# A change to a kernel

A Trainium2 kernel in raw Bass. Each change is traced through the code before it is run; then its result is given, and at the end why.

## The inputs

From the reference program:

~~~python
kernel_name = 'mk_decoder_postln_d4_seqx_r8_6d6d22'
~~~

The reference program's inputs, by name, type and shape:

~~~text
x: float32 [4, 512, 128]
ctx_1024: float32 [4, 154, 128]
mask_BxS2_if1: int32 [4, 154]
mask_BxSxS2_ik0: int32 [4, 512, 154]
mask_BxS2_bk0: bool [4, 154]
L0_attn_Wq: float32 [128, 128]
L0_attn_Wk: float32 [128, 128]
L0_attn_Wv: float32 [128, 128]
L0_xattn_w_q: float32 [128, 128]
L0_xattn_w_k: float32 [128, 128]
L0_xattn_w_v: float32 [128, 128]
L0_xattn_w_o: float32 [128, 128]
L0_ffn_gate_weight: float32 [16, 128]
L0_ffn_e_bias: float32 [16]
L0_ffn_gate_proj: float32 [16, 64, 128]
L0_ffn_up_proj: float32 [16, 64, 128]
L0_ffn_down_proj: float32 [16, 128, 64]
L1_attn_q_proj_weight: float32 [128, 128]
L1_attn_k_proj_weight: float32 [128, 128]
L1_attn_v_proj_weight: float32 [128, 128]
L1_attn_o_proj_weight: float32 [128, 128]
L1_xattn_Wq: float32 [128, 128]
L1_xattn_Wkv: float32 [16, 128]
L1_xattn_Wc: float32 [128, 128]
L1_ffn_ln_g: float32 [128]
L1_ffn_ln_b: float32 [128]
L1_ffn_attn_w: float32 [128, 128]
L1_ffn_attn_b: float32 [128]
L1_ffn_gate_w: float32 [128, 8]
L1_ffn_w1: float32 [8, 128, 512]
L1_ffn_b1: float32 [8, 512]
L1_ffn_w2: float32 [8, 512, 128]
L1_ffn_b2: float32 [8, 128]
L1_ffn_next_w: float32 [128, 128]
L1_ffn_next_b: float32 [128]
L2_attn_wq1: float32 [16, 128, 8]
L2_attn_wk1: float32 [16, 128, 8]
L2_attn_wq2: float32 [16, 128, 8]
L2_attn_wk2: float32 [16, 128, 8]
L2_attn_wv: float32 [16, 128, 8]
L2_attn_ln_gamma: float32 [128]
L2_attn_ln_beta: float32 [128]
L2_attn_lamb: float32 []
L2_xattn_W_kv: float32 [128, 256]
L2_xattn_b_kv: float32 [256]
L2_xattn_W_q: float32 [128, 128]
L2_xattn_b_q: float32 [128]
L2_xattn_W_o: float32 [128, 128]
L2_xattn_b_o: float32 [128]
L2_ffn_gate_w: float32 [128, 64]
L2_ffn_shared_gate_w: float32 [128, 1]
L2_ffn_shared_gate_up_w: float32 [128, 512]
L2_ffn_shared_down_w: float32 [256, 128]
L2_ffn_expert_gate_up_w: float32 [64, 128, 128]
L2_ffn_expert_down_w: float32 [64, 64, 128]
L3_attn_Wqkv: float32 [384, 128]
L3_attn_bqkv: float32 [384]
L3_attn_Wproj: float32 [128, 128]
L3_attn_bproj: float32 [128]
L3_attn_scale: float32 []
L3_xattn_ln_x_g: float32 [128]
L3_xattn_ln_x_b: float32 [128]
L3_xattn_ln_l_g: float32 [128]
L3_xattn_ln_l_b: float32 [128]
L3_xattn_q_gamma: float32 [64]
L3_xattn_k_gamma: float32 [64]
L3_xattn_W_q: float32 [128, 128]
L3_xattn_W_kv: float32 [128, 256]
L3_xattn_W_out: float32 [128, 128]
L3_xattn_b_out: float32 [128]
L3_ffn_Wqkv: float32 [6, 128, 3072]
L3_ffn_q_scale: float32 [6, 64]
L3_ffn_k_scale: float32 [6, 64]
L3_ffn_Wo: float32 [6, 1024, 128]
L3_ffn_ln_g: float32 [6, 128]
L3_ffn_ln_b: float32 [6, 128]
L3_ffn_W1: float32 [6, 128, 682]
L3_ffn_b1: float32 [6, 682]
L3_ffn_W2: float32 [6, 341, 128]
L3_ffn_b2: float32 [6, 128]
~~~

## The kernel

This version passes the check below. Parts that the changes do not touch are left out, as marked.

~~~python
from contextlib import ExitStack
import concourse.bass as bass
from concourse import mybir
F32 = mybir.dt.float32
BF16 = mybir.dt.bfloat16
I32 = mybir.dt.int32
U32 = mybir.dt.uint32
ALU = mybir.AluOpType
ACT = mybir.ActivationFunctionType
AX = mybir.AxisListType
P = 128
B, S, D = 4, 512, 128
CTX = 154
T = B * S
QT = S // P
NT = T // P
# ... lines 17 to 28 left out
def ds(start, size):
    return bass.ds(start, size)
_USED = {}
def room(nc, stack):
    def sbuf(name, shape, dtype=F32):
        _USED[name] = n = _USED.get(name, 0) + 1
        return stack.enter_context(nc.sbuf_tensor(f"{name}_{n}", shape, dtype))
    return sbuf
def signals(nc, stack, *names):
    handles = {}
    for name in (*names, "held"):
        _USED[name] = n = _USED.get(name, 0) + 1
        handles[name] = stack.enter_context(nc.semaphore(f"{name}_{n}"))
    return handles
# ... lines 43 to 48 left out
def hold(engine, s, sem, value):
    engine.wait_ge(sem, value)
    engine.sem_inc(s["held"], 1)
class Chain:
    def __init__(self, engine, sem, before=0):
        self.engine, self.sem, self.before, self.n = engine, sem, before, 0
    def step(self, instruction):
        self.n += 1
        instruction.then_inc(self.sem, 1)
        self.engine.wait_ge(self.sem, self.before + self.n)
class Chip:
    pass
def open_chip(nc, stack):
    g = Chip()
    sbuf = room(nc, stack)
    g.x = sbuf("x_tokens", [P, NT, D])
    g.xT = sbuf("x_transposed", [P, T])
# ... lines 66 to 83 left out
    g.banks = stack.enter_context(nc.psum_tensor("banks", [P, 8, S], F32))
    g.bank = [g.banks[:, i, :] for i in range(8)]
    return g
def load_chip(nc, g, io):
    with ExitStack() as stack:
        s = signals(nc, stack, "loaded", "cast_done", "filled", "cleared", "patterns_done", "columns_ready",
                    "columns_stored")
        with nc.Block() as block:
            @block.tensor
            def _(pe):
                pe.wait_ge(g.cast_loaded, 112)
                pe.wait_ge(s["filled"], 1)
# ... lines 96 to 100 left out
            def _(sp):
                sp.dma_start(g.x[:, :, :], io["x"].rearrange("b (t p) d -> p (b t) d", p=P)).then_inc(s["loaded"], 16)
                sp.dma_start(g.xT[:, :], io["xT"]).then_inc(s["loaded"], 16)
# ... lines 104 to 115 left out
            def _(dve):
                nc.vector.memset(g.ones_bf[:, :], 1.0).then_inc(s["filled"], 1)
                nc.vector.memset(g.power[:, :], -0.5).then_inc(s["filled"], 1)
                nc.vector.memset(g.zero[:, :], 0.0).then_inc(s["filled"], 1)
                nc.vector.memset(g.ones[:, :], 1.0).then_inc(s["filled"], 1)
# ... lines 121 to 128 left out
            def _(act):
                act.wait_ge(s["filled"], 4)
                nc.scalar.activation(g.warm[:, :], g.zero[:, :], ACT.Exp).then_inc(s["filled"], 1)
        clear(nc, s)
def finish(nc, g, source, y, w_out=None, bias_row=None):
    with ExitStack() as stack:
        sbuf = room(nc, stack)
        yT = sbuf("fin_yT", [P, 2, S])
# ... lines 137 to 147 left out
        with nc.Block() as block:
# ... lines 149 to 208 left out
            def _(act):
# ... lines 210 to 219 left out
                if source == "heads":
                    for b in range(B):
# ... lines 222 to 224 left out
                        nc.scalar.activation(yT[:, b % 2, :], g.bank[b % 2][:, :], ACT.Copy).then_inc(s["yT_evacuated"], 1)
# ... lines 226 to 247 left out
    def __init__(self, w, context, parts, bias=None):
        self.w, self.context, self.parts, self.bias = w, context, parts, bias
# ... lines 250 to 254 left out
        sbuf = room(nc, stack)
        nk = CTX if values.context else S
        whole = g.ctxT if values.context else g.xT
# ... lines 258 to 338 left out
def attend(nc, g, q_parts, k_parts, rows, out, context, causal=False, key_bias=None, mask=None):
# ... lines 340 to 343 left out
    C = n_kt
# ... lines 345 to 349 left out
    RING = 4
    QUAD = PAIRS // 2
    with ExitStack() as stack:
        sbuf = room(nc, stack)
# ... lines 354 to 374 left out
        def after(engine, name, count):
            if not isinstance(count, int) or count > 0:
                engine.wait_ge(s[name], count)
        def pairs_of(slot, engine):
            slot(0, 0, 0)
            with engine.Fori(0, B - 1) as b:
                for a in range(1, PAIRS):
                    slot(b * PAIRS + a, b, a)
                slot(b * PAIRS + PAIRS, b + 1, 0)
            for a in range(1, PAIRS):
                slot((B - 1) * PAIRS + a, B - 1, a)
# ... lines 386 to 453 left out
        def pe_turned(pe, n, ring, k):
# ... lines 455 to 458 left out
            for e in range(2):
# ... lines 460 to 462 left out
                nc.tensor.matmul(t_bank[e][:, q0:S], k_stack[ring][rows_e, k0:k0 + P], q_stack[ring][rows_e, q0:S],
                                 start=plain, stop=True, skip_group_check=True).then_inc(s["turned_ready"], 1)
# ... lines 465 to 528 left out
        def pool_rows(pool, b, a, u, quad):
            hold(pool, s, s["values_done"], quad * C + C)
            nc.gpsimd.tensor_copy(pair_rows[u][:, :, :, 0:DH + 1],
                                  tile_rows[:, ds(b * n_kt, n_kt), ds(a * 2, 2), :]).then_inc(s["rows_copied"], 1)
# ... lines 533 to 544 left out
        with nc.Block() as block:
# ... lines 546 to 557 left out
            def _(pe):
# ... lines 559 to 581 left out
                pe.sem_inc(s["max_turned"], 2)
                pe.sem_inc(s["values_done"], C)
                pe.sem_inc(s["heads_ready"], 1)
                pe.wait_ge(s["filled"], fills)
# ... lines 586 to 604 left out
            def _(act):
# ... lines 606 to 619 left out
                act.sem_inc(s["exp_done"], 4)
                act.sem_inc(s["headsT_copied"], 1)
# ... lines 622 to 627 left out
            def _(pool):
                pool.wait_ge(s["filled"], fills)
# ... lines 630 to 640 left out
            def _(dve):
# ... lines 642 to 651 left out
                dve.sem_inc(s["max_done"], 4)
                dve.sem_inc(s["out_done"], 1)
                for buffer in cleared:
                    nc.vector.memset(buffer[:, :], 0.0).then_inc(s["filled"], 1)
                for buffer in pair_rows:
                    nc.vector.memset(buffer[:, :, :, :], 0.0).then_inc(s["filled"], 1)
                dve.wait_ge(s["filled"], fills)
# ... lines 659 to 668 left out
def load(nc, g, copies, ones=(), zeros=()):
    with ExitStack() as stack:
        s = signals(nc, stack, "loaded", "filled")
        with nc.Block() as block:
# ... lines 673 to 678 left out
            def _(dve):
                for buffers, value in ((ones, 1.0), (zeros, 0.0)):
                    for dst in buffers:
                        nc.vector.memset(dst, value).then_inc(s["filled"], 1)
# ... lines 683 to 687 left out
        sbuf = room(nc, stack)
# ... lines 689 to 712 left out
        sbuf = room(nc, stack)
# ... lines 714 to 725 left out
        sbuf = room(nc, stack)
# ... lines 727 to 754 left out
def count_best_rows(nc, g, w_q, iota, ones_column, key_bias, taken):
    with ExitStack() as stack:
        sbuf = room(nc, stack)
# ... lines 758 to 764 left out
        with nc.Block() as block:
            @block.tensor
            def _(pe):
                with pe.Fori(0, B) as b:
# ... lines 769 to 771 left out
                    for t in range(QT):
                        nc.tensor.matmul(g.bank[1 + t][:, 0:CTX], qT[:, t * P:(t + 1) * P],
                                         g.ctxT[:, ds(b * CTX, CTX)], start=True, stop=True).then_inc(s["scores_ready"], 1)
# ... lines 775 to 812 left out
def differential_attention_2(nc, g, io):
    with ExitStack() as stack:
        sbuf = room(nc, stack)
        w = {n: sbuf(f"w_{n}", [P, D]) for n in ("q1", "k1", "q2", "k2", "v")}
        parts = {n: sbuf(f"{n}_parts", [P, 3, T], BF16) for n in ("q1", "k1", "q2", "k2")}
# ... lines 818 to 828 left out
def differ(nc, g, out, gamma, beta, lamb):
    with ExitStack() as stack:
        sbuf = room(nc, stack)
# ... lines 832 to 837 left out
        with nc.Block() as block:
            @block.gpsimd
            def _(pool):
                with pool.Fori(0, B) as b:
# ... lines 842 to 846 left out
            def _(dve):
# ... lines 848 to 853 left out
                with dve.Fori(0, B) as b:
                    here = ds(b * QT, QT)
# ... lines 856 to 877 left out
def context_attention_2(nc, g, io):
    with ExitStack() as stack:
        sbuf = room(nc, stack)
# ... lines 881 to 894 left out
        with ExitStack() as inner:
            s = signals(nc, inner, "masked")
# ... lines 897 to 907 left out
def spread_experts(nc, g, combine, n_experts, parts):
    with ExitStack() as stack:
        sbuf = room(nc, stack)
        split = sbuf("split", [P, 3, NT, n_experts], BF16)
        left = sbuf("split_left", [P, NT, n_experts])
        s = signals(nc, stack, "split_done", "turned", "stored")
        with nc.Block() as block:
# ... lines 915 to 922 left out
            def _(pe):
                pe.wait_ge(s["split_done"], 4)
                for n in range(3 * B):
# ... lines 926 to 928 left out
                    for t in range(QT):
                        ins = nc.tensor.matmul(g.bank[n % 4][0:n_experts, t * P:(t + 1) * P],
# ... lines 931 to 934 left out
            def _(act):
                for n in range(3 * B):
                    j, b = n % 3, n // 3
                    act.wait_ge(s["turned"], n + 1)
                    nc.scalar.activation(parts[0:n_experts, j, b * S:(b + 1) * S], g.bank[n % 4][0:n_experts, :],
                                         ACT.Copy).then_inc(s["stored"], 1)
        clear(nc, s)
def router_logits(nc, g, w, n_out, logits):
    with ExitStack() as stack:
        s = signals(nc, stack, "ready", "stored")
        with nc.Block() as block:
            @block.tensor
            def _(pe):
                for t in range(NT):
                    ins = nc.tensor.matmul(g.bank[t // QT][:, (t % QT) * P:(t % QT) * P + n_out],
                                           g.xT[:, t * P:(t + 1) * P], w[:, 0:n_out], start=True, stop=True)
# ... lines 951 to 959 left out
def choose_top(nc, step, choice, n_experts, k, top, buf):
    v = choice[:, :, 0:n_experts]
    def wide(x):
        return x.unsqueeze(2).to_broadcast([P, NT, n_experts])
    for t in range(NT):
        step(nc.vector.max(top[:, t, :], choice[:, t, 0:n_experts]))
    least = wide(top[:, :, k - 1])
    step(nc.vector.tensor_tensor(buf.above[:, :, :], v, least, ALU.is_gt))
    step(nc.vector.tensor_tensor(buf.equal[:, :, :], v, least, ALU.is_equal))
    step(nc.vector.tensor_reduce(buf.count[:, :], buf.above[:, :, :], AX.X, ALU.add))
    step(nc.vector.tensor_scalar(buf.count[:, :], buf.count[:, :], -1.0, float(k), ALU.mult, ALU.add))
    step(nc.vector.tensor_tensor_scan(buf.order[:, :, :].rearrange("p t e -> p (t e)"),
                                      buf.goes_on[:, :, :].rearrange("p t e -> p (t e)"),
                                      buf.equal[:, :, :].rearrange("p t e -> p (t e)"), 0.0, ALU.mult, ALU.add))
    step(nc.vector.tensor_tensor(buf.order[:, :, :], buf.order[:, :, :], wide(buf.count[:, :]), ALU.is_le))
    step(nc.vector.tensor_tensor(buf.order[:, :, :], buf.order[:, :, :], buf.equal[:, :, :], ALU.mult))
    step(nc.vector.tensor_tensor(buf.chosen[:, :, :], buf.order[:, :, :], buf.above[:, :, :], ALU.add))
class TopBuffers:
    def __init__(self, sbuf, n_experts):
        self.above = sbuf("top_above", [P, NT, n_experts])
        self.equal = sbuf("top_equal", [P, NT, n_experts])
        self.order = sbuf("top_order", [P, NT, n_experts])
        self.chosen = sbuf("top_chosen", [P, NT, n_experts])
        self.goes_on = sbuf("top_goes_on", [P, NT, n_experts])
# ... lines 984 to 1066 stand in the diff
            @block.vector
            def _(dve):
# ... lines 1069 to 1083 stand in the diff
def grouped_experts_0(nc, g, io):
    E, G, K = 16, 4, 4
    with ExitStack() as stack:
        sbuf = room(nc, stack)
        yT = sbuf("yT", [P, T])
        parts = sbuf("combine_parts", [E, 3, T], BF16)
        select = sbuf("expert_select", [E, E // 2 * P], BF16)
        with ExitStack() as inner:
            sbuf = room(nc, inner)
            w, bias, choose_f = sbuf("router_w", [P, E]), sbuf("router_bias", [P, E]), sbuf("select_f", [E, E // 2 * P])
            logits, scores = sbuf("router_logits", [P, NT, E]), sbuf("router_scores", [P, NT, E])
            choice = sbuf("router_choice", [P, NT, E])
            pair, best2 = sbuf("pair_sum", [P, NT, G]), sbuf("best_two", [P, NT, G])
            wins, rank = sbuf("group_wins", [P, NT]), sbuf("group_rank", [P, NT, G])
            top = sbuf("top8", [P, NT, 8])
            total = sbuf("total", [P, NT])
            buf = TopBuffers(sbuf, E)
            load(nc, g, [(w[:, :], io["L0_ffn_gate_weight"]), (bias[:, :], io["L0_ffn_e_bias"]),
                         (choose_f[:, :], io["c_select16"]), (buf.goes_on[:, :, :], io["c_goes_on16"])])
            router_logits(nc, g, w, E, logits)
            s = signals(nc, inner, "exp_done", "routed")
            with nc.Block() as block:
# ... lines 1106 to 1109 left out
                def _(dve):
                    step = Chain(dve, s["routed"]).step
                    tt, ts = nc.vector.tensor_tensor, nc.vector.tensor_scalar
                    step(nc.vector.tensor_copy(select[:, :], choose_f[:, :]))
# ... lines 1114 to 1137 left out
                    step(nc.vector.tensor_reduce(total[:, :], scores[:, :, :], AX.X, ALU.add))
                    step(ts(total[:, :], total[:, :], 1e-20, None, ALU.add))
                    step(nc.vector.reciprocal(total[:, :], total[:, :]))
                    step(tt(scores[:, :, :], scores[:, :, :], total[:, :].unsqueeze(2).to_broadcast([P, NT, E]), ALU.mult))
            clear(nc, s)
            spread_experts(nc, g, scores, E, parts)
        experts(nc, g, io["L0_ffn_pairs"], E // 2, E, parts, select, yT)
        finish(nc, g, "transposed", yT)
def limited_experts_2(nc, g, io):
    E, K, CAPACITY = 64, 8, 64
    C = E + 1
    n_pairs = E // 2 + 2
    with ExitStack() as stack:
        sbuf = room(nc, stack)
        yT = sbuf("yT", [P, T])
        parts = sbuf("combine_parts", [C, 3, T], BF16)
        select = sbuf("expert_select", [C, n_pairs * P], BF16)
        with ExitStack() as inner:
            sbuf = room(nc, inner)
            w, choose_f = sbuf("router_w", [P, C]), sbuf("select_f", [C, n_pairs * P])
            logits, combine = sbuf("router_logits", [P, NT, C]), sbuf("combine", [P, NT, C])
            probs = sbuf("router_probs", [P, NT, E])
            most, total = sbuf("router_most", [P, NT]), sbuf("total", [P, NT])
# ... lines 1161 to 1170 left out
            s = signals(nc, inner, "shifted", "exp_done", "routed", "chosen_done", "counted")
            with nc.Block() as block:
# ... lines 1173 to 1178 left out
                def _(pe):
                    pe.wait_ge(s["chosen_done"], 1)
                    for t in range(NT):
                        dst = g.bank[t // 8][:, (t % 8) * E:(t % 8 + 1) * E]
                        nc.tensor.matmul(dst, before[:, :], chosen[:, t, :], start=True, stop=False,
                                         skip_group_check=True)
                        ins = nc.tensor.matmul(dst, all_ones[:, :], running[:, t, :], start=False, stop=True,
                                               skip_group_check=True)
                    ins.then_inc(s["counted"], 1)
                @block.vector
                def _(dve):
# ... lines 1190 to 1193 left out
                    step(nc.vector.tensor_copy(select[:, :], choose_f[:, :]))
# ... lines 1195 to 1200 left out
                    step(nc.vector.tensor_reduce(total[:, :], probs[:, :, :], AX.X, ALU.add))
                    step(nc.vector.reciprocal(total[:, :], total[:, :]))
                    step(tt(probs[:, :, :], probs[:, :, :], wide(total[:, :]), ALU.mult))
# ... lines 1204 to 1208 left out
                    dve.sem_inc(s["chosen_done"], 1)
                    step(tt(probs[:, :, :], probs[:, :, :], buf.chosen[:, :, :], ALU.mult))
                    step(nc.vector.tensor_reduce(total[:, :], probs[:, :, :], AX.X, ALU.add))
                    step(nc.vector.reciprocal(total[:, :], total[:, :]))
                    step(tt(probs[:, :, :], probs[:, :, :], wide(total[:, :]), ALU.mult))
# ... lines 1214 to 1221 left out
            spread_experts(nc, g, combine, C, parts)
        experts(nc, g, io["L2_ffn_pairs"], n_pairs, C, parts, select, yT)
        finish(nc, g, "transposed", yT)
def fixed_experts_1(nc, g, io):
    E, F = 8, 4
    PACK = 2 * F * P + F + 1
    with ExitStack() as stack:
        sbuf = room(nc, stack)
# ... lines 1230 to 1234 left out
        with ExitStack() as inner:
# ... lines 1236 to 1243 left out
            with nc.Block() as block:
# ... lines 1245 to 1256 left out
                def _(dve):
                    with dve.Fori(0, B // 2) as i:
                        for u in range(2):
                            b = i * 2 + u
                            nc.vector.tensor_copy(z[:, u], g.x[:, ds(b * QT, QT), :]).then_inc(s["z_done"], 1)
# ... lines 1262 to 1307 left out
        with ExitStack() as inner:
            sbuf = room(nc, inner)
            w = [sbuf(f"fixed_w{u}", [P, PACK]) for u in range(2)]
            hidden = [sbuf(f"fixed_h{u}", [P, F, 2 * P]) for u in range(2)]
# ... lines 1312 to 1315 left out
            w_loaded = (s["w_loaded0"], s["w_loaded1"])
            x_view = xaT[:, :].rearrange("p (m n) -> p m n", m=2)
            o_view = outT[:, :].rearrange("p (m n) -> p m n", m=2)
            with nc.Block() as block:
                @block.sync
                def _(sp):
                    with sp.Fori(0, E // 2) as i:
                        for u in range(2):
                            sp.wait_ge(s["y_done"], i * 2 + u + 1)
                            sp.dma_start(w[u][:, :], io["L1_ffn_experts"][ds(i * 2 + u, 1), :, :].rearrange(
                                "e p n -> p (e n)")).then_inc(w_loaded[u], 16)
                @block.tensor
                def _(pe):
                    with pe.Fori(0, E // 2) as i:
                        for u in range(2):
                            e = i * 2 + u
                            pe.wait_ge(w_loaded[u], i * 16 + 16)
# ... lines 1333 to 1347 left out
                        for u in range(2):
                            e = i * 2 + u
                            pe.wait_ge(s["y_done"], e + 3)
# ... lines 1351 to 1354 left out
                def _(act):
                    act.sem_inc(s["h_done"], 8)
                    act.sem_inc(s["y_done"], 2)
                    nc.scalar.activation(scrap[:, :], g.zero[:, :], ACT.Gelu).then_inc(s["warmed"], 1)
                    with act.Fori(0, E // 2) as i:
# ... lines 1360 to 1367 left out
                        for u in range(2):
                            e = i * 2 + u
                            act.wait_ge(s["y_ready"], e + 1)
                            nc.scalar.activation(y[u][:, :], g.bank[4 + u][:, 0:256], ACT.Identity,
                                                 bias=w[u][:, PACK - 1:PACK]).then_inc(s["y_done"], 1)
# ... lines 1373 to 1378 left out
                    act.wait_ge(s["warmed"], 1)
                    nc.scalar.activation(scrap[:, :], g.zero[:, :], ACT.Exp).then_inc(s["warmed"], 1)
            clear(nc, s)
        finish(nc, g, "transposed", outT)
def linear_attention_3(nc, g, io):
    SMALL = 1e-3
    with ExitStack() as stack:
        sbuf = room(nc, stack)
# ... lines 1387 to 1402 left out
        with nc.Block() as block:
            @block.tensor
            def _(pe):
                with pe.Fori(0, B) as b:
# ... lines 1407 to 1413 left out
                    pe.wait_ge(s["y_done"], b * 2 + 2)
# ... lines 1415 to 1417 left out
            def _(act):
                act.sem_inc(s["out_done"], 1)
# ... lines 1420 to 1427 left out
            def _(dve):
                dve.sem_inc(s["lin_done"], 3)
                with dve.Fori(0, B) as b:
# ... lines 1431 to 1453 left out
                    nc.vector.tensor_tensor(kv[:, :], feat[0][:, :], kv_sum[:, :], ALU.mult).then_inc(s["y_done"], 1)
                    dve.wait_ge(s["y_done"], b * 2 + 1)
                    nc.vector.tensor_tensor(y[:, :], kv[:, :], above[:, :], ALU.mult).then_inc(s["y_done"], 1)
        clear(nc, s)
        finish(nc, g, "transposed", outT)
def sparse_or_soft_attention_0(nc, g, io):
    with ExitStack() as stack:
        sbuf = room(nc, stack)
# ... lines 1462 to 1465 left out
        with ExitStack() as inner:
# ... lines 1467 to 1469 left out
            with nc.Block() as block:
                @block.vector
                def _(dve):
# ... lines 1473 to 1475 left out
                    dve.wait_ge(s["total"], 1)
# ... lines 1477 to 1480 left out
                def _(pe):
                    pe.wait_ge(s["summed"], 2)
                    nc.tensor.matmul(g.bank[0][:, 0:1], all_ones[:, :], absolute[:, :], start=True,
                                     stop=True).then_inc(s["total"], 1)
# ... lines 1485 to 1502 left out
def sorted_attention(nc, g, w, flag, no_flag, y):
    steps = list(sorting_steps())
    with ExitStack() as stack:
        sbuf = room(nc, stack)
# ... lines 1507 to 1521 left out
        with nc.Block() as block:
            @block.gpsimd
            def _(pool):
                with pool.Fori(0, B // 2) as i:
                    for u in range(2):
                        nc.gpsimd.tensor_copy(src[u][:, :], g.xT[:, ds((i * 2 + u) * S, S)]).then_inc(s["src_copied"], 1)
# ... lines 1528 to 1575 left out
            def _(act):
# ... lines 1577 to 1608 left out
                act.sem_inc(s["qk_copied"], 1)
                act.sem_inc(s["v_copied"], 1)
                act.sem_inc(s["scores_copied"], 2)
                act.sem_inc(s["turned_copied"], 2)
                act.sem_inc(s["y_copied"], 1)
                act.sem_inc(s["y_ready"], 2)
# ... lines 1615 to 1621 left out
            def _(dve):
                def sort(b, u, step, chain):
                    src_buf, dst = scores[u], buf_a
                    for size, mirrored in steps:
                        half = size // 2
# ... lines 1627 to 1633 left out
                        nc.vector.tensor_tensor(o[:, :, 0:half], low, high_back, ALU.max).then_inc(s["chain"], 1)
                        nc.vector.tensor_tensor(o[:, :, half:size], low_back, high, ALU.min).then_inc(s["chain"], 1)
# ... lines 1636 to 1639 left out
                nc.vector.memset(ones[:, :], 1.0).then_inc(s["filled"], 1)
                dve.wait_ge(s["filled"], 1)
                dve.sem_inc(s["soft_scaled"], 1)
                dve.sem_inc(s["turned"], 1)
# ... lines 1644 to 1683 left out
def latent_attention_3(nc, g, io):
    HEADS, WIDE = 2, 64
# ... lines 1686 to 1689 left out
        sbuf = room(nc, stack)
# ... lines 1691 to 1700 left out
def latent_projections(nc, g, io, qT, kT, v, bias_columns, bias_rows, w_out, b_out):
    HEADS, WIDE = 2, 64
# ... lines 1703 to 1705 left out
        sbuf = room(nc, stack)
# ... lines 1707 to 1924 left out
def latent_heads(nc, g, qT, kT, v, bias_columns, bias_rows, headsT):
    HEADS, WIDE = 2, 64
    TILES = QT + 2
    RING = 4
    LAST = TILES - 1
    narrow = CTX - P
    with ExitStack() as stack:
        sbuf = room(nc, stack)
# ... lines 1933 to 1948 left out
        def half(e):
# ... lines 1950 to 1952 left out
        with nc.Block() as block:
            @block.tensor
            def _(pe):
# ... lines 1956 to 1978 left out
                def turned(b, k):
# ... lines 1980 to 1987 left out
                    for e in range(HEADS):
                        nc.tensor.matmul(g.bank[4 + e][:, :], kT[b][half(e), k * P:(k + 1) * P], qT[b][half(e), :],
                                         start=False, stop=True, skip_group_check=True).then_inc(s["turned_ready"], 1)
# ... lines 1991 to 2008 left out
                pe.wait_ge(s["filled"], fills)
# ... lines 2010 to 2027 left out
            def _(act):
# ... lines 2029 to 2053 left out
                act.wait_ge(s["filled"], fills)
# ... lines 2055 to 2064 left out
            def _(pool):
                def add(b, k):
# ... lines 2067 to 2069 left out
                    for e in range(HEADS):
                        total = totals[b % 2][e]
# ... lines 2072 to 2076 left out
                def split(b):
# ... lines 2078 to 2080 left out
                    parts = max_parts[:, :, :, :].rearrange("p q e i -> p e q i")
                    nc.gpsimd.tensor_copy(parts[:, :, :, 0], minus_max[:, :, :]).then_inc(s["first_done"], 1)
                    pool.wait_ge(s["first_done"], b + 1)
                    nc.gpsimd.tensor_tensor(left[:, :, :], minus_max[:, :, :], parts[:, :, :, 0], ALU.subtract).then_inc(s["left_done"], 1)
                    pool.wait_ge(s["left_done"], b + 1)
                    nc.gpsimd.tensor_copy(parts[:, :, :, 1], left[:, :, :]).then_inc(s["second_done"], 1)
                    pool.wait_ge(s["second_done"], b + 1)
                    nc.gpsimd.tensor_tensor(parts[:, :, :, 2], left[:, :, :], parts[:, :, :, 1], ALU.subtract).then_inc(s["third_done"], 1)
                pool.wait_ge(s["filled"], fills)
# ... lines 2090 to 2096 left out
            def _(dve):
# ... lines 2098 to 2113 left out
                nc.vector.memset(ones[:, :], 1.0).then_inc(s["filled"], 1)
                nc.vector.memset(ones_bf[:, :], 1.0).then_inc(s["filled"], 1)
                nc.vector.memset(max_parts[:, :, :, :], 0.0).then_inc(s["filled"], 1)
                for e in range(HEADS):
                    nc.vector.memset(last_probs[e][:, :], 0.0).then_inc(s["filled"], 1)
# ... lines 2119 to 2128 left out
def local_attention_layers_3(nc, g, io):
    LAYERS, HEADS, WIDE = 6, 16, 64
    HP = HEADS * WIDE // P
# ... lines 2132 to 2137 left out
    half = WIDE // 2
# ... lines 2139 to 2145 left out
    with ExitStack() as stack:
        sbuf = room(nc, stack)
        yT = sbuf("loc_yT", [P, T])
# ... lines 2149 to 2200 left out
        def when(engine, name, count):
            if not isinstance(count, int) or count > 0:
                engine.wait_ge(s[name], count)
# ... lines 2204 to 2212 left out
        with nc.Block() as block:
            @block.sync
            def _(sp):
# ... lines 2216 to 2224 left out
                def whole_layer(layer, following, u):
# ... lines 2226 to 2229 left out
                    sp.dma_start(w_o[:, :], io["L3_ffn_Wo"][ds(layer, 1)]).then_inc(s["o_loaded"], 16)
# ... lines 2231 to 2233 left out
                    sp.dma_start(pack[:, :], io["L3_ffn_pack"][ds(layer, 1)]).then_inc(s["pack_loaded"], 16)
# ... lines 2235 to 2315 left out
            def _(pe):
# ... lines 2317 to 2346 left out
                def turned(n, u):
                    when(pe, "heads_done", n)
                    pe.wait_ge(s["rows_copied"], n + 1)
                    for h in range(2):
                        nc.tensor.matmul(g.bank[4 + h][:, 0:SPAN], adder_of[h][:, :], adder[:, :],
                                         start=True, stop=False, skip_group_check=True)
                    for j in (*range(NB), -1):
                        for r in range(2):
                            for i, cols, qs in blocks(r):
# ... lines 2356 to 2358 left out
                                for h in range(2):
                                    rows = slice(h * WIDE, (h + 1) * WIDE)
                                    ins = nc.tensor.matmul(g.bank[4 + h][r * BLOCK:(r + 1) * BLOCK, cols],
                                                           kT[u][rows, key:key + BLOCK],
                                                           qT[u][rows, r * HALF + qs.start:r * HALF + qs.stop],
                                                           start=False, stop=(j == -1), skip_group_check=True)
                    ins.then_inc(s["turned_ready"], 1)
                def direct(m, u):
# ... lines 2367 to 2371 left out
                    for h in range(2):
                        nc.tensor.matmul(g.bank[2 + h][:, 0:SPAN], g.ident_bf[:, :], band_direct[:, :, :],
                                         start=True, stop=False, skip_group_check=True)
                    for t in range(QT):
                        for e in range(2):
                            first = (2 * t + e) * BLOCK
                            for h in range(2):
                                rows = slice(h * WIDE, (h + 1) * WIDE)
                                ins = nc.tensor.matmul(g.bank[2 + h][e * BLOCK:(e + 1) * BLOCK, t * SEEN:(t + 1) * SEEN],
                                                       qT[u][rows, first:first + BLOCK], kT[u][rows, first:first + SEEN],
                                                       start=False, stop=(t == QT - 1), skip_group_check=True)
                    ins.then_inc(s["direct_ready"], 1)
                def values(n, u):
                    pe.wait_ge(s[f"edge_sent{u}"], n * 8 + (16 - 8 * u))
                    hold(pe, s, s["exp_done"], n * 2 + 2)
                    for first, of_v in ((0, True), (HALF, False)):
                        for j in (*range(NB), -1):
                            for r in range(2):
                                keys = slice(r * BLOCK, (r + 1) * BLOCK)
                                for i, cols, qs in blocks(r):
                                    if i != j:
                                        continue
                                    for h in range(2):
# ... lines 2395 to 2401 left out
                                        ins = nc.tensor.matmul(g.bank[4 + r][at, first + qs.start:first + qs.stop], lhs,
                                                               probs[keys, h, cols], start=(j == 0 and of_v),
                                                               stop=False, skip_group_check=True)
# ... lines 2405 to 2423 left out
                def hidden(f, banks, at, name):
# ... lines 2425 to 2436 left out
                def batch(k, f):
                    now = ((k // B) % 2) * (HP * QKV)
                    following = (((k + 1) // B) % 2) * (HP * QKV)
                    for hp in range(HP):
# ... lines 2441 to 2456 left out
                        if f is not None and hp == 1:
                            pe.wait_ge(s["y_half_done"], f + 1)
# ... lines 2459 to 2464 left out
                        if f is not None and hp == LAST:
                            pe.wait_ge(s["y_done"], f + 2)
# ... lines 2467 to 2469 left out
                        if f is not None:
# ... lines 2471 to 2476 left out
                            if hp == 4:
                                pe.wait_ge(s["pack_loaded"], (f // B) * 16 + 16)
                                pe.wait_ge(s["v_copied"], n + 2)
                                hidden(f, GATE_BANKS, INNER, "gate_ready")
                            if hp == 5:
                                pe.wait_ge(s["v_copied"], n + 2)
                                hidden(f, A_BANKS, 0, "a_ready")
                            if hp == 6:
                                feed_back(f)
                        values(n, u)
                pe.wait_ge(s["qkv_loaded"], 16)
                pe.wait_ge(s["xs_done"], 2)
                pe.wait_ge(s["xv_done"], 1)
                pe.wait_ge(s["band_done"], 2 * QT + 7)
                pe.wait_ge(s["heads_picked"], 16 * 4)
                qk(0, 0, 0)
                qk(0, 0, 1)
                project_v(0, 0)
                turn_qk(0)
                qk(1, QKV, 0)
                qk(1, QKV, 1)
# ... lines 2498 to 2504 stand in the diff
                project_out(f, 0)
                pe.wait_ge(s["y_half_done"], f + 1)
                project_out(f, 1)
                turn_shifted(f)
                turn_z(f)
                hidden(f, GATE_BANKS, INNER, "gate_ready")
                pe.wait_ge(s["gelu_done"], f * NC + NC)
                hidden(f, A_BANKS, 0, "a_ready")
                feed_back(f)
            @block.scalar
            def _(act):
                def square_part(m, j):
                    act.wait_ge(s["qk_ready"], m * 2 + (j + 1))
                    when(act, "norms_done", m * 2 + (j - 1))
                    nc.scalar.activation(square[:, 2 * j:2 * j + 2, :].rearrange("p t d -> p (t d)"), g.bank[3 * j][:, :],
                                         ACT.Square).then_inc(s["squared"], 1)
                def inverse_norms(m, j):
# ... lines 2522 to 2552 left out
                def lower_half(b):
                    nc.scalar.activation(xs[0:64, :], yT[0:64, ds(b * S, S)], ACT.Copy).then_inc(s["xs_done"], 1)
# ... lines 2555 to 2566 left out
                def gelus(f):
                    nc.scalar.preload_act_table_set("gelu_and_others")
                    for i, c in enumerate(CHUNK_ORDER):
                        width = CHUNKS[c][1]
                        act.wait_ge(s["gate_ready"], f * NC + (i + 1))
# ... lines 2572 to 2575 left out
                def batch(k, f):
                    for hp in range(HP):
# ... lines 2578 to 2586 left out
                        if hp == 5:
                            when(act, "y_done", k)
# ... lines 2589 to 2617 left out
                with act.Fori(1, BATCHES) as k:
# ... lines 2619 to 2626 left out
            def _(dve):
                def groups(view):
                    return view.rearrange("p t (e d) -> p (t e) d", d=WIDE)
                def rotate(m, j):
# ... lines 2631 to 2635 left out
                    src = g.bank[3 * j][:, :].rearrange("p (e two d) -> p e two d", two=2, d=half)[:, :, ::-1, :]
                    nc.vector.tensor_tensor(
                        sin_part[:, tiles, :].rearrange("p t (e two d) -> p (t e) two d", two=2, d=half), src,
                        table[:, 1, tiles, :].rearrange("p t (e two d) -> p (t e) two d", two=2, d=half),
# ... lines 2640 to 2667 left out
                def upper_half(b):
                    nc.vector.tensor_copy(xs[64:P, 1:S], yT[64:P, ds(b * S, S - 1)]).then_inc(s["xs_done"], 1)
# ... lines 2670 to 2677 left out
                def add_out(f, part):
                    dve.wait_ge(s["o_ready"], f * 2 + (part + 1))
                    if part == 0:
                        nc.vector.tensor_tensor(y_b[:, :], yT[:, ds((f % B) * S, S)], g.bank[7][:, :],
                                                ALU.add).then_inc(s["y_half_done"], 1)
                        return
                    dve.wait_ge(s["y_half_done"], f + 1)
# ... lines 2685 to 2708 left out
                def new_state(f):
                    dve.wait_ge(s["f_ready"], f + 1)
                    nc.vector.scalar_tensor_tensor(yT[:, ds((f % B) * S, S)], g.bank[6][:, :], pack[:, G_AT + 2:G_AT + 3],
                                                   y_b[:, :], ALU.add, ALU.add).then_inc(s["y_done"], 1)
                def batch(k, f, new_layer=None):
                    for hp in range(HP):
                        n = k * HP + hp
                        if not isinstance(n, int) or n > 0:
                            before = (hp - 1) % HP
                            if hp == 0:
                                parts = None if k_minus(k, 2) is None else (k - 1) * 2
                            else:
                                parts = None if f is None else f * 2 + 1 + before // (HP // 2)
# ... lines 2722 to 2747 left out
                dve.sem_inc(s["y_done"], 1)
                nc.vector.tensor_copy(yT[:, :], g.xT[:, :]).then_inc(s["state_ready"], 1)
# ... lines 2750 to 2844 left out
        on = np.ones((P, NT, e), np.float32)
# ... lines 2846 to 2866 left out
def _lay_out(lay, np):
# ... lines 2868 to 2887 left out
    down = np.concatenate([lay.pop("L2_ffn_expert_down_w").reshape(32, P, D),
# ... lines 2889 to 2938 left out
~~~

## The check

Each version is built for the chip and then run in the instruction-level simulator with its race detector on. The run must end, and the outputs must be finite and agree with the reference within bounds. A version can fail by a data race, a semaphore race, a deadlock, NaN or inf, wrong values, a read of memory that it has not written, or a refusal by the build. The simulator fills memory that was never written with NaN and refuses most reads of bytes that still belong to an earlier tile. The race detector takes semaphore waits and drains, with what follows from them, as order. Queue order serves between TensorE's matmuls and transposes, except in the row-tile case below; on another engine it does not order a compute instruction's write after an earlier compute instruction's read, whatever the distance. It also counts as data races, when nothing orders them, two engines on one PSUM bank and 32-partition quadrant, reads included; two matmuls from different row tiles of one tiling mode into one bank and quadrant; and two Pool instructions in which different Q7 cores both read or both write the same 16 partitions, the cores being counted from each operand's start partition. A wait on an engine's compute instruction covers its earlier compute instructions. Most reads of SBUF or PSUM bytes last written under another tensor's name are refused, padding included.

## Change 1, to the kernel above

~~~diff
--- before.py
+++ after.py
@@ -984,83 +984,87 @@
         self.count = sbuf("top_count", [P, NT])
 def experts(nc, g, weights, n_pairs, n_experts, parts, select, yT):
     half = T // 2
+    RING, LOOPED = 4, (n_pairs - 2) // 4
     with ExitStack() as stack:
         sbuf = room(nc, stack)
-        w = [sbuf(f"expert_w{u}", [P, 3 * P]) for u in range(2)]
+        w = [sbuf(f"expert_w{u}", [P, 3 * P]) for u in range(RING)]
         gated = [sbuf(f"gated{i}", [P, S]) for i in range(2)]
         product = [sbuf(f"product{i}", [P, S]) for i in range(2)]
         hidden = [sbuf(f"hidden{i}", [P, S]) for i in range(2)]
         nothing = sbuf("nothing", [P, S], BF16)
         scrap = sbuf("scrap", [P, 1])
-        s = signals(nc, stack, "filled", "w_loaded0", "w_loaded1", "w_used", "up_ready", "gated_done", "product_done",
-                    "hidden_done", "y_done", "y_half_done", "y_stored", "warmed")
-        w_loaded = (s["w_loaded0"], s["w_loaded1"])
+        s = signals(nc, stack, "filled", "w_loaded0", "w_loaded1", "w_loaded2", "w_loaded3", "gate_ready", "up_ready",
+                    "weight_ready", "gated_done", "product_done", "hidden_done", "y_done", "y_half_done", "y_stored",
+                    "warmed")
+        w_loaded = [s[f"w_loaded{u}"] for u in range(RING)]
         banks = [g.bank[2:5], g.bank[5:8]]
+        def pairs_of(engine, h, step):
+            with engine.Fori(0, LOOPED) as i:
+                for c in range(RING):
+                    step(i * RING + c, h * n_pairs + c, i, False)
+            for m in range(LOOPED * RING, n_pairs):
+                step(m, h * n_pairs + m, 0, m == n_pairs - 1)
         with nc.Block() as block:
             @block.sync
             def _(sp):
-                with sp.Fori(0, 2) as h:
-                    with sp.Fori(0, n_pairs // 2) as i:
-                        for u in range(2):
-                            m = h * n_pairs + i * 2 + u
-                            sp.wait_ge(s["w_used"], m + 1)
-                            sp.dma_start(w[u][:, :], weights[ds(i * 2 + u, 1), :, :].rearrange("a p n -> p (a n)")
-                                         ).then_inc(w_loaded[u], 16)
+                for h in range(2):
+                    def fetch(m, total, i, last):
+                        u = total % RING
+                        sp.wait_ge(s["y_done"], i * (2 * RING) + (2 * total + 4))
+                        sp.dma_start(w[u][:, :], weights[ds(m, 1), :, :].rearrange("a p n -> p (a n)")
+                                     ).then_inc(w_loaded[u], 16)
+                    pairs_of(sp, h, fetch)
             @block.tensor
             def _(pe):
-                def up(h, a, m, u, blk):
-                    n = m * 2 + blk
-                    pe.wait_ge(s["hidden_done"], n + 1)
-                    x = g.xT[:, ds(h * half + blk * S, S)]
+                def up(h, m, total, i, blk):
+                    u, x = total % RING, g.xT[:, h * half + blk * S:h * half + (blk + 1) * S]
+                    if blk == 0:
+                        pe.wait_ge(w_loaded[u], i * 16 + (total // RING + 1) * 16)
+                    pe.wait_ge(s["hidden_done"], i * (2 * RING) + (2 * total + blk + 1))
                     gate_bank, up_bank, weight_bank = banks[blk]
-                    nc.tensor.matmul(gate_bank[:, :], w[u][:, 0:P], x, start=True, stop=True)
-                    nc.tensor.matmul(up_bank[:, :], w[u][:, P:2 * P], x, start=True, stop=True)
+                    nc.tensor.matmul(gate_bank[:, :], w[u][:, 0:P], x, start=True,
+                                     stop=True).then_inc(s["gate_ready"], 1)
+                    nc.tensor.matmul(up_bank[:, :], w[u][:, P:2 * P], x, start=True,
+                                     stop=True).then_inc(s["up_ready"], 1)
                     for j in range(3):
-                        ins = nc.tensor.matmul(weight_bank[:, :], select[0:n_experts, ds(a * P, P)],
-                                               parts[0:n_experts, j, ds(h * half + blk * S, S)],
+                        ins = nc.tensor.matmul(weight_bank[:, :], select[0:n_experts, ds(m * P, P)],
+                                               parts[0:n_experts, j, h * half + blk * S:h * half + (blk + 1) * S],
                                                start=(j == 0), stop=(j == 2))
-                    ins.then_inc(s["up_ready"], 1)
-                def down(m, u, blk):
-                    pe.wait_ge(s["hidden_done"], m * 2 + (blk + 3))
-                    ins = nc.tensor.matmul(g.bank[blk][:, :], w[u][:, 2 * P:3 * P], hidden[blk][:, :],
-                                           start=False, stop=True, skip_group_check=True)
-                    ins.then_inc(s["y_done"], 1)
-                pe.sem_inc(s["w_used"], 2)
-                pe.sem_inc(s["y_done"], 2)
+                    ins.then_inc(s["weight_ready"], 1)
+                def down(total, i, blk):
+                    u = total % RING
+                    pe.wait_ge(s["hidden_done"], i * (2 * RING) + (2 * total + blk + 3))
+                    nc.tensor.matmul(g.bank[blk][:, :], w[u][:, 2 * P:3 * P], hidden[blk][:, :],
+                                     start=False, stop=True, skip_group_check=True).then_inc(s["y_done"], 1)
+                pe.sem_inc(s["y_done"], 2 * RING + 4)
                 pe.wait_ge(s["filled"], 1)
-                with pe.Fori(0, 2) as h:
-                    pe.wait_ge(s["y_stored"], h * 2 + 2)
+                for h in range(2):
+                    if h:
+                        pe.wait_ge(s["y_stored"], 2)
                     for blk in range(2):
                         nc.tensor.matmul(g.bank[blk][:, :], nothing[:, 0:P], nothing[:, :], start=True, stop=True)
-                    with pe.Fori(0, n_pairs // 2) as i:
-                        m = h * n_pairs + i * 2
-                        pe.wait_ge(w_loaded[0], h * (8 * n_pairs) + i * 16 + 16)
-                        up(h, i * 2, m, 0, 0)
-                        up(h, i * 2, m, 0, 1)
-                        down(m, 0, 0)
-                        pe.wait_ge(w_loaded[1], h * (8 * n_pairs) + i * 16 + 16)
-                        up(h, i * 2 + 1, m + 1, 1, 0)
-                        down(m, 0, 1)
-                        pe.drain().then_inc(s["w_used"], 1)
-                        up(h, i * 2 + 1, m + 1, 1, 1)
-                        down(m + 1, 1, 0)
-                        down(m + 1, 1, 1)
-                        pe.drain().then_inc(s["w_used"], 1)
+                    def both(m, total, i, last):
+                        up(h, m, total, i, 1)
+                        down(total, i, 0)
+                        if not last:
+                            up(h, m + 1, total + 1, i, 0)
+                        down(total, i, 1)
+                    up(h, 0, h * n_pairs, 0, 0)
+                    pairs_of(pe, h, both)
                     pe.drain().then_inc(s["y_half_done"], 1)
             @block.scalar
             def _(act):
-                act.sem_inc(s["y_stored"], 2)
                 nc.scalar.activation(scrap[:, :], g.zero[:, :], ACT.Silu).then_inc(s["warmed"], 1)
-                with act.Fori(0, 2) as h:
+                for h in range(2):
                     with act.Fori(0, n_pairs) as a:
                         for blk in range(2):
-                            n = h * (n_pairs * 2) + a * 2 + blk
-                            act.wait_ge(s["up_ready"], n + 1)
+                            n = a * 2 + (h * (n_pairs * 2) + blk)
+                            act.wait_ge(s["gate_ready"], n + 1)
                             act.wait_ge(s["product_done"], n + 1)
                             nc.scalar.activation(gated[blk][:, :], banks[blk][0][:, :], ACT.Silu).then_inc(s["gated_done"], 1)
                     act.wait_ge(s["y_half_done"], h + 1)
                     for blk in range(2):
-                        nc.scalar.activation(yT[:, ds(h * half + blk * S, S)], g.bank[blk][:, :],
+                        nc.scalar.activation(yT[:, h * half + blk * S:h * half + (blk + 1) * S], g.bank[blk][:, :],
                                              ACT.Copy).then_inc(s["y_stored"], 1)
                 act.wait_ge(s["warmed"], 1)
                 nc.scalar.activation(scrap[:, :], g.zero[:, :], ACT.Exp).then_inc(s["warmed"], 1)
@@ -1069,15 +1073,17 @@
                 nc.vector.memset(nothing[:, :], 0.0).then_inc(s["filled"], 1)
                 dve.sem_inc(s["hidden_done"], 2)
                 dve.sem_inc(s["product_done"], 2)
-                with dve.Fori(0, 2) as h:
+                for h in range(2):
                     with dve.Fori(0, n_pairs) as a:
                         for blk in range(2):
-                            n = h * (n_pairs * 2) + a * 2 + blk
+                            n = a * 2 + (h * (n_pairs * 2) + blk)
                             dve.wait_ge(s["gated_done"], n + 1)
+                            dve.wait_ge(s["up_ready"], n + 1)
                             nc.vector.tensor_tensor(product[blk][:, :], gated[blk][:, :], banks[blk][1][:, :],
                                                     ALU.mult).then_inc(s["product_done"], 1)
                             dve.wait_ge(s["product_done"], n + 3)
-                            dve.wait_ge(s["y_done"], n + 1)
+                            dve.wait_ge(s["weight_ready"], n + 1)
+                            dve.wait_ge(s["y_done"], n + (2 * RING + 3))
                             nc.vector.tensor_tensor(hidden[blk][:, :], product[blk][:, :], banks[blk][2][:, :],
                                                     ALU.mult).then_inc(s["hidden_done"], 1)
         clear(nc, s)
@@ -2498,7 +2504,7 @@
                 direct(0, 0)
                 batch(0, None)
                 with nc.Fori(1, BATCHES, engines=(mybir.EngineType.PE,), hint_back_edge=True,
-                             head_slot={mybir.EngineType.PE: 110}) as k:
+                             head_slot={mybir.EngineType.PE: 160}) as k:
                     batch(k, k - 1)
                 f = BATCHES - 1
                 pe.wait_ge(s["v_copied"], BATCHES * HP + 1)
~~~

### Trace

1. The diff, hunk by hunk.
 - `experts` header: `RING, LOOPED = 4, (n_pairs - 2) // 4`. `w` goes from two to four tiles of `[P, 3 * P]` F32, which is 1536 bytes per partition each.
 - Semaphores: `w_used` goes; `w_loaded2`, `w_loaded3`, `gate_ready` and `weight_ready` come.
 - `pairs_of`: a loop of `LOOPED` trips of four pairs, then an unrolled tail, for both halves.
 - Sync: `fetch` waits on `y_done` instead of `w_used`.
 - Tensor: `up` signals each of gate, up and weight separately. `down` keeps `y_done`, whose opening credit goes from 2 to `2 * RING + 4`. The two `w_used` drains go.
 - Scalar: waits on `gate_ready`; the opening `y_stored` credit goes; `h` is unrolled.
 - Vector: new waits on `up_ready` and `weight_ready`; the `y_done` wait becomes `n + (2 * RING + 3)`.
 - Local attention layers: `head_slot` goes from 110 to 160.

2. Pair coverage. Callers use `n_pairs` = 8 (`E // 2`) and 34 (`E // 2 + 2`). For 8, `LOOPED` = 1: loop pairs 0 to 3, tail 4 to 7. For 34, `LOOPED` = 8: loop pairs 0 to 31, tail 32 and 33. Every pair is visited once, and the last call has `last` true, so `up(h, m + 1, ...)` never asks for pair `n_pairs`.

3. Does the slot stay consistent between fetch and use? In the loop `total` is `h * n_pairs + c`, and i adds multiples of four pairs, so `total % RING` is right. For 34 and h = 1 the first total is 34, slot 2, on both engines. In `both` at c = 3, h = 0, the next pair has total 4 and slot 0, waiting for `i * 16 + 32`: at i = 0 that is the second load of slot 0. At h = 1, total 34, the wait is (34 // 4 + 1) * 16 = 144, the ninth load of slot 2 (2, 6, ..., 34). The counts agree.

4. PSUM banks and the `hidden_done` counts. `up` of block n (2 * total + blk) waits for n + 1 with a credit of 2, so n - 1 real increments, which means hidden n - 2 is finished. That product read the same three banks; the hidden step itself follows the product and gated steps for that block. Gate, up and weight banks are therefore free. `down` of block n waits n + 3, meaning hidden n is written. Both close.

5. Early signals. ScalarE reads `banks[blk][0]` after `gate_ready`, while TensorE writes the up bank: these are different banks (2 and 3, or 5 and 6). DVE reads the up bank after `up_ready` and the weight bank after `weight_ready`, whose increment is on the third matmul. Each signal is attached to the producing matmul, which the Trainium skill's PSUM page calls a completion signal. No bank collision is opened.

6. The `y_done` credit against DVE. The credit is 2 * 4 + 4 = 12. Hidden n overwrites the buffer read by down n - 2; when that is finished, `y_done` is 12 + (n - 1) = n + 11. The wait is `n + (2 * RING + 3)` = n + 11. For n = 0 and 1 it asks 11 and 12, met by the credit; for n = 2 it asks 13, which is down 0 finished. This fits exactly and fixes the scale: finished downs are `y_done` - 12.

7. Is the same credit right for the fetch? The line is `sp.wait_ge(s["y_done"], i * (2 * RING) + (2 * total + 4))`. For pair N overall the value is 2N + 4. Slot N % 4 was last read by pair N - 4, whose second down brings `y_done` to 12 + 2(N - 3) = 2N + 6. The wait is two short: it asks for 2N + 4, which is reached when pair N - 5 is finished.

8. By hand, h = 0.
 - N = 0, 1, 2, 3 wait for 4, 6, 8, 10; slots 0 to 3 are empty, so starting is proper.
 - N = 4 waits for 12. With `n_pairs` = 8 this is the tail call m = 4, total 4, i = 0; with 34 it is i = 1, c = 0: 8 + 4 = 12. The credit `pe.sem_inc(s["y_done"], 2 * RING + 4)` is already 12, before any matmul.
 - So the load of pair 4 into `w[0]` may be issued right behind that of pair 3, while pair 0 still needs `w[0]` for its two ups and two downs.
 - N = 5 waits for 14, meaning both downs of pair 0; `w[1]` is still to be read by the downs of pair 1.
 The middle trip N = 16 waits for 36, 24 downs, pairs 0 to 11; pair 12, in slot 0, is not covered. The last N = 67 with 34 pairs waits for 138, 126 downs, pairs 0 to 62; pair 63 holds slot 3 and is not covered.

9. Does another wait cover it? The sync engine has only that wait in `fetch`; it does not wait on `w_loaded`. The removed `w_used` drains had ordered the reload after both downs. Nothing replaces them for pair N - 4. The load of pair 4 into `w[0]` is thus unordered with the load of pair 0 into `w[0]`, and with the TensorE reads of `w[0]`. The Trainium skill's DMA page says that two DMAs through the same engine or queue are not ordered except by a completion semaphore, so queue order does not help.

10. A second consequence: loads 0 and 4 both increment `w_loaded0` and may be in flight together, so the wait for 16 can be met by a mixture of their increments. That is a semaphore hazard from the same missing order. The overlapping writes of `w[0]` occur as the second DMA moves its data, and its increments land after that data. The memory conflict is met earlier.

11. Remaining places. For h = 1 PE waits `y_stored` 2 before clearing banks 0 and 1, and ScalarE stores them only after `y_half_done` from a drain. `nothing` is filled before use. DVE's `y_done` waits carry across halves as n does. The two extra weight tiles add 3072 bytes; a full total cannot be formed. What `head_slot` 160 does in the builder is not shown, so nothing rests on it.

12. Forecast. The compute signals are consistent, but the reload threshold is one pair short of the ring. At the fifth fetch the credit alone satisfies it on every schedule, so a DMA write into `w[0]` is unordered with pair 0's load and its matmul reads. A data race is expected in the first experts block, ahead of the semaphore overlap of step 10 and of any wrong values.

Verdict before the run: it fails with a data race (chance of passing: 4 in 100).

### Result

The version failed with a data race.

~~~text
RaceCondition: Single-core race (core 0)
WRITE(expert_w0_1) without proper synchronization with prior op WRITE(expert_w0_1) that updates w_loaded0_1 to 16, but this WRITE only waited on w_loaded0_1 >= 0. Both are SDMA packets (numbered per (queue, engine) ring, over the whole run, in the order their producers registered them): prior is packets on HWDGE queue of SP (qSPDynamicHW) engines 0,1,2,3,4,5,6,7,8,9,10,11,12,13,14,15 (#80 on engine 0); current is packets on HWDGE queue of SP (qSPDynamicHW) engines 0,1,2,3,4,5,6,7,8,9,10,11,12,13,14,15 (#84 on engine 0): same ring (engine 0), but no packet from #80 up to (not including) #84 car [cut]
Prior Instruction I-4483 :  SP DMACopy wait:S[y_done_1]>=4 out=[dt.float32@expert_w0_1_set:[[384, 128], [1, 384]]] in=[dt.float32@in_L0_ffn_pairs_dram_set:[[384, 128], [1, 384]]] queue=qSPDynamicHW mode=Copy oob_is_err=True cce_op=AluOpType.bypass single_packet=False ant_dge_precooked=True  update:S[w_loaded0_1]+=16
Current Instruction I-4493 :  SP DMACopy wait:S[y_done_1]>=12 out=[dt.float32@expert_w0_1_set:[[384, 128], [1, 384]]] in=[dt.float32@in_L0_ffn_pairs_dram_set+196608:[[384, 128], [1, 384]]] queue=qSPDynamicHW mode=Copy oob_is_err=True cce_op=AluOpType.bypass single_packet=False ant_dge_precooked=True  update:S[w_loaded0_1]+=16
~~~

## Trying a fix

Step 7 found it. Both messages' DMAs are SP fetches into `expert_w0_1`: pair 0, I-4483, waiting for 4, and pair 4, I-4493, waiting for 12, which the opening credit already meets. The fetch must ask for 2N + 6, so pair 4 waits for 14.

~~~diff
--- before.py
+++ after.py
@@ -1011,5 +1011,5 @@
                     def fetch(m, total, i, last):
                         u = total % RING
-                        sp.wait_ge(s["y_done"], i * (2 * RING) + (2 * total + 4))
+                        sp.wait_ge(s["y_done"], i * (2 * RING) + (2 * total + 6))
                         sp.dma_start(w[u][:, :], weights[ds(m, 1), :, :].rearrange("a p n -> p (a n)")
                                      ).then_inc(w_loaded[u], 16)
~~~

Pairs 0 to 3 wait for 6, 8, 10 and 12, all within the credit of 12. Pair 4 waits for 14, both downs of pair 0, which follow its ups and the `w_loaded0` wait, so the loads no longer overlap. No deadlock follows, since pair N waits only for pair N - 4. The DVE count is untouched and no space is added. What remains open is a second fault behind this one, with `head_slot` 160 the least visible. Chance of passing: 86 in 100.

The patched version passed the check.

The run confirms that the raised threshold cures the fault; the patched version was not run on a chip. "Both messages' DMAs" is wrong: there is one message, which names two DMAs. The four-tile ring stays, and all that is given up is issuing each reload one pair earlier, which was never safe. No second place needs mending. `head_slot` 160 passed with the rest, and no run tested it alone.

## Why change 1 failed

The deciding rule is in the Trainium skill's DMA page: a shared engine or queue does not order a write after an earlier DMA's write; the wait for the earlier DMA's full completion count does.

Before the change, the `w_used` drain came after both `down` calls of the slot's last reader, and those followed PE's wait for that slot's load. A chip could be harmed too, pair 0's weights being overwritten before or during use (not run).

The trace in hindsight. The forecast was right, and by the real cause. Steps 7 and 8 decided it, and their counts hold when recounted, through to N = 67, where the wait is 138 and 140 is needed.

Step 4 is false in "That product read the same three banks": the `hidden` multiplication reads only `banks[blk][2]`, while the gate bank is read by the activation and the up bank by `product`. Its conclusion stands.

The result settles which pair of accesses is reported first: load against load, not load against matmul. Step 10's overlap on `w_loaded0` has the same origin; the patched version lacks it, since load 4 now follows the downs of pair 0. Step 11 rested nothing on `head_slot`; the patched version keeps 160.

To carry over. When a ring's refill waits on a semaphore with an opening credit, compare the threshold for refill N with the credit plus all increments through the last reader of N − RING, starting at the first reused slot.
